# A change to a kernel

A Trainium2 kernel in raw Bass. Each change is traced through the code before it is run; then its result is given, and at the end why.

## The inputs

From the reference program:

~~~python
kernel_name = 'mk_recurrent_d2_jaxref_r8_e3ce61'
~~~

The reference program's inputs, by name, type and shape:

~~~text
L0_attn_x: float32 [16, 256, 128]
L0_attn_phazor: float32 [128, 2]
L0_attn_phazor_init: float32 [128, 2]
L0_attn_last_conv_re: float32 [128]
L0_attn_last_conv_im: float32 [128]
L0_ffn_router_w: float32 [128, 32]
L0_ffn_w_gate: float32 [32, 128, 96]
L0_ffn_w_up: float32 [32, 128, 96]
L0_ffn_w_down: float32 [32, 96, 128]
L0_ffn_sh_gate: float32 [128, 256]
L0_ffn_sh_up: float32 [128, 256]
L0_ffn_sh_down: float32 [256, 128]
L0_ffn_sh_gate_w: float32 [128, 1]
L1_attn_wq: float32 [128, 128]
L1_attn_bq: float32 [128]
L1_attn_wk: float32 [128, 128]
L1_attn_bk: float32 [128]
L1_attn_wv: float32 [128, 128]
L1_attn_bv: float32 [128]
L1_ffn_w_gate: float32 [8, 128]
L1_ffn_w_fc: float32 [8, 64, 128]
L1_ffn_w_proj: float32 [8, 128, 64]
~~~

## The kernel

This version passes the check below. Parts that the changes do not touch are left out, as marked.

~~~python
from contextlib import ExitStack
import concourse.bass as bass
from concourse import mybir
ALU = mybir.AluOpType
ACT = mybir.ActivationFunctionType
AX = mybir.AxisListType
F32 = mybir.dt.float32
BF16 = mybir.dt.bfloat16
I32 = mybir.dt.int32
U32 = mybir.dt.uint32
P = 128
SEQ = 256
NSEQ = 16
NT = NSEQ * SEQ // P
GT = 4
NG = NT // GT
GW = GT * P
E0, I0, TOP0 = 32, 96, 4
ISH = 256
E1, I1 = 8, 64
CH1 = E1 * I1 // P
NH = 2
HT = NT // NH
ST = -(-(HT * P * TOP0 + E0 * (P - 1)) // P // GT) * GT
SG = ST // GT
FSEQ = NSEQ // 2
VW = P + 1
NORM_AT = {-1: 3, 3: 4, 5: 5, 8: 6, 10: 7}
BATCHES = ((0, 2), (2, 2), (4, 1), (5, 1), (6, 1), (7, 1))
BT = 8
PRE, EARLY = 5, 2
EPS = 1e-5
SCALE = float(P) ** -0.5
class Chain:
    def __init__(self, eng, sem):
        self.eng, self.sem, self.n, self.base = eng, sem, 0, 0
    def mark(self, ins):
        self.n += 1
        ins.then_inc(self.sem, 1)
        return self.base + self.n
    def after(self, mark):
        self.eng.wait_ge(self.sem, mark)
    def link(self, ins):
        self.after(self.mark(ins))
    def link_beside(self, step, count):
        done = [0]
        def link(ins):
            m = self.mark(ins)
            if done[0] < count:
                step(done[0])
                done[0] += 1
            self.after(m)
        return link
def turned(b):
    return NORM_AT.get(b)
def summed(b):
    for ahead in (2, 1):
        if b >= 0 and turned(b + ahead) is not None:
            return 2 * turned(b + ahead) + 2 - ahead
    return None
def gated(b):
    if b == -1:
        return 0
    for k, (first, count) in enumerate(BATCHES[1:], 1):
        if turned(b - 2) == first + count - 1:
            return k
    return None
def batch_of(b):
    for k, (first, count) in enumerate(BATCHES):
        if first <= b // 2 < first + count:
            return k, b - 2 * first
def rsqrt_steps(nc, link, y, v, h):
    w = y.shape[-1]
    yi, vi, half, t = y.bitcast(I32), v.bitcast(I32), h[:, 0:w], h[:, w:2 * w]
    link(nc.vector.tensor_scalar(yi, vi, 1, None, ALU.logical_shift_right))
    nc.vector.tensor_scalar(half, v, -0.5, None, ALU.mult)
    link(nc.vector.tensor_scalar(yi, yi, -1.0, float(0x5F3759DF), ALU.mult, ALU.add))
    for _ in range(3):
        link(nc.vector.tensor_tensor(t, y, y, ALU.mult))
        link(nc.vector.tensor_tensor(t, t, half, ALU.mult))
        link(nc.vector.scalar_tensor_tensor(out=y, in0=t, scalar=1.5, in1=y, op0=ALU.add, op1=ALU.mult))
def build(nc, x, phazor, phazor_init, last_re, last_im, router_w, w_gate, w_up, w_down, sh_gate, sh_up,
          sh_down, sh_gate_w, wq, bq, wk, bk, wv, bv, w_gate1, w_fc, w_proj, out):
    slot_rows = [nc.dram_tensor(f"slot_rows{r}", [ST * P, P], F32, kind="Internal").ap() for r in range(NH)]
    expert_rows = [nc.dram_tensor(f"expert_rows{r}", [ST * P, P], F32, kind="Internal").ap() for r in range(NH)]
# ... lines 86 to 90 left out
    with ctx:
        def sb(name, shape, dt=F32):
            return ctx.enter_context(nc.sbuf_tensor(name, shape, dt))
        def sem(name):
            return ctx.enter_context(nc.semaphore(name))
        x_tok = sb("x_tok", [P, NT, P])
        xn_tok = sb("xn_tok", [P, NT, P])
        xnT = sb("xnT", [P, NT * P])
        sh_tok = sb("sh_tok", [P, NT, P])
        w_gu = sb("w_gu", [P, E0, 2 * I0])
# ... lines 101 to 105 left out
        ident = sb("ident", [P, P])
# ... lines 107 to 116 left out
        w1T = sb("w1T", [P, 2 * P + 2])
        fcT = sb("fcT", [P, CH1, P])
# ... lines 119 to 123 left out
        expert_sel = sb("expert_sel", [P, CH1, P], BF16)
# ... lines 125 to 173 left out
        gath = [buf[:, u * 2 * TOP0 * P:(u + 1) * 2 * TOP0 * P].rearrange("p (n d) -> p n d", d=P)
                for buf in (onehot[:].rearrange("p n e -> p (n e)"), route_tmp[:].rearrange("p a n -> p (a n)"))
                for u in range(2)]
        hg = [rows_4[:, 2 * u:2 * u + 2, :].rearrange("p a (b n) -> p (a b) n", n=SEQ) for u in range(2)]
        s_rec = tab_tmp
        xn1 = rec[:].rearrange("p c (a d) -> p (c a) d", d=P)
        f_sb = trig[:].rearrange("p a t -> p (a t)")[:, 0:2 * SEQ].rearrange("p (a d) -> p a d", d=P)
        f_act = out_cs[:].rearrange("p c (a d) -> p (c a) d", d=P)
        f_w = [sb(f"f_w{u}", [P, 2 * TOP0]) for u in range(2)]
        st1 = sb("st1", [P, 4, 6])
        mv1 = sb("mv1", [P, 4, 2])
        v1 = sb("v1", [P, 4])
        r1 = sb("r1", [P, 4])
        t1 = sb("t1", [P, 8])
        key_of = hs_h[0][:, 0, :]
        v_sb = w_gu[:].rearrange("p e n -> p (e n)")[:, 0:2 * VW].rearrange("p (a d) -> p a d", a=2)
        lg1 = sb("lg1", [P, NT, E1])
        g8, g8_i = top8[:, 0:BT, :], top8_i[:, 0:BT, :]
        g8_f = sb("g8_f", [P, BT, 2])
        gd = sb("gd", [P, BT])
        gth = sb("gth", [P, BT])
        gw2 = sb("gw2", [P, BT, 2])
        gates = sb("gates", [P, BT, E1])
        gates2 = sb("gates2", [P, BT, E1])
        gate_parts = sb("gate_parts", [P, BT, P // E1, E1], BF16)
        gT = [logits[:].rearrange("p t e -> p (t e)").bitcast(BF16)[:, u * BT * P:(u + 1) * BT * P]
              for u in range(2)]
        nmx = sb("nmx", [P, 2])
        den = sb("den", [P, 2])
        rden = sb("rden", [P, 2])
        pr = hs_h[1]
        pT = hs_t[1]
        mth = sb("mth", [P, SEQ])
        mg = sb("mg", [P, 2, P])
        o_sb = [sb(f"o_sb{u}", [P, 2, P]) for u in range(2)]
        bv_all, bv_rest = mth[0:3, 0:VW], mg[:].rearrange("p a d -> p (a d)")[0:3, 0:VW]
        bv_parts = o_sb[0][0:3, :, :].rearrange("p a d -> p (a d)").bitcast(BF16)[:, 0:3 * VW].rearrange("p (k d) -> p k d", k=3)
        fin = [raw_fc[:, 2 * u:2 * u + 2, :] for u in range(2)]
        ps = ctx.enter_context(nc.psum_tensor("ps", [P, 8, 512], F32))
        def bank(n, width=512):
            return ps[:, n, 0:width]
# ... lines 215 to 272 left out
        c_lg = sem("c_lg")
        c_lgs = sem("c_lgs")
        d_qk = sem("d_qk")
        d_v = sem("d_v")
        d_h = sem("d_h")
        d_qks = sem("d_qks")
        d_vs = sem("d_vs")
        d_hg = sem("d_hg")
# ... lines 281 to 284 left out
        d_gTs = sem("d_gTs")
        d_gb = sem("d_gb")
        d_hs = sem("d_hs")
        d_s = sem("d_s")
        d_nmx = sem("d_nmx")
        biases = sem("biases")
        parts_zero = sem("parts_zero")
        d_p = sem("d_p")
        d_pT = sem("d_pT")
        d_pTs = sem("d_pTs")
        d_o = sem("d_o")
        d_os = sem("d_os")
# ... lines 297 to 301 left out
        N_W = 12
        N_FILL = 6
        RANKS_AFTER, IDS_AFTER = 2, 4
        N = NH * SG
        def half_starts(n):
            return n % SG == 0
        def half_ends(n):
            return n % SG == SG - 1
        def turned_s(n):
            b = PRE - 1 + n // 2
            return b if n and n % 2 == 0 and b < NSEQ else None
        def norm_step(n):
            since = n - (NH * SG + 1 - 5 * FSEQ // 2)
            return (since // 5, since % 5) if since >= 0 else (0, -1)
        block = ctx.enter_context(nc.Block())
        @block.sync
        def _(sp):
# ... lines 319 to 346 left out
            for k in (1, 2):
                sp.dma_start(expert_sel[k * E1:(k + 1) * E1, :, :], expert_sel[0:E1, :, :]).then_inc(sel_in, 16)
            sp.wait_ge(zero_set, 1)
            for r in range(NH):
# ... lines 351 to 354 left out
                if r == 0:
                    sp.dma_start(w_gu[:, :, 0:I0], w_gate.rearrange("e h i -> h e i")).then_inc(we_in, 16)
                    sp.dma_start(w_gu[:, :, I0:2 * I0], w_up.rearrange("e h i -> h e i")).then_inc(we_in, 16)
                    sp.dma_start(w_dn[:].rearrange("i (e h) -> i e h", e=E0),
                                 w_down.rearrange("e i h -> i e h")).then_inc(we_in, 16)
            def store(r, it, slot):
                sp.wait_ge(e_out, r * SG + it + 1)
                sp.dma_start(expert_groups[r][bass.ds(it, 1), :, :].rearrange("a p n -> (a p) n"),
                             eo[slot]).then_inc(e_stored[slot], 16)
            def load(r, it, slot):
                if not (isinstance(it, int) and it < 4 and r == 0):
                    sp.wait_ge(e_xT, r * SG + it - 4 + 1)
                sp.dma_start(rows[slot], slot_groups[r][bass.ds(it, 1), :, :]
                             .rearrange("a p n -> (a p) n")).then_inc(rows_in[slot], 16)
            LAG = 7
# ... lines 370 to 382 left out
            def store_out(b, u):
                sp.wait_ge(d_fin, b + 1)
                sp.dma_start(out_rows[bass.ds(b, 1), :, :, :].rearrange("a p t d -> (a p) t d"),
                             fin[u]).then_inc(stored[u], 16)
# ... lines 387 to 393 left out
            for s in range(2):
                sp.wait_ge(stored[s], 16 * NSEQ // 2)
        @block.gpsimd
        def _(pool):
# ... lines 398 to 406 left out
            g.iota(iota_e[:], [[1, E0]], base=0, channel_multiplier=0,
                   allow_small_or_imprecise_dtypes=True).then_inc(pool_c, 1)
            g.iota(iota_t1[:], [[1, SEQ]], base=1, channel_multiplier=0,
                   allow_small_or_imprecise_dtypes=True).then_inc(pool_c, 1)
            g.iota(iota_p[:], [[1, 1]], base=0, channel_multiplier=1,
                   allow_small_or_imprecise_dtypes=True).then_inc(pool_c, 1)
            g.tensor_copy(ident_bf[:], ident[:]).then_inc(pool_c, 1)
            chain.link(g.memset(expert_sel[:], 1.0))
            chain.link(g.affine_select(out=expert_sel[:], in_=expert_sel[:], compare_op=ALU.is_ge, fill=0.0,
                                       base=0, pattern=[[P, CH1], [1, P]], channel_multiplier=-I1))
            g.affine_select(out=expert_sel[:], in_=expert_sel[:], compare_op=ALU.is_ge, fill=0.0,
                            base=I1 - 1, pattern=[[-P, CH1], [-1, P]], channel_multiplier=I1).then_inc(pool_c, 1)
            def scaled(dst, table, by):
                return g.tensor_scalar(dst, table, by, None, ALU.mult)
            def cmul(re, im, ar, ai, br, bi, t0, t1):
                scaled(re, ar, br)
                scaled(im, ai, br)
                scaled(t0, ai, bi)
                chain.link(scaled(t1, ar, bi))
                g.tensor_tensor(re, re, t0, ALU.subtract)
                return g.tensor_tensor(im, im, t1, ALU.add)
# ... lines 428 to 443 left out
            for r in range(NH):
                pool.wait_ge(filled[r], 16 * N_FILL)
                for t in range(HT):
                    if t in (0, GT):
                        pool.wait_ge(slots_ready, r * 2 + 1 + t // GT)
                    for k in range(TOP0):
                        n = (r * HT + t) * TOP0 + k
                        g.indirect_dma_start(
                            out=slot_rows[r], out_offset=bass.IndirectOffsetOnAxis(ap=slot_of[:, n:n + 1], axis=0),
                            in_=xn_tok[:, r * HT + t, :], in_offset=None).then_inc(sent[r], 16)
            for b in range(NSEQ):
                r = b // (NSEQ // NH)
# ... lines 456 to 466 left out
        def _(pe):
            pe.wait_ge(pool_c, 1)
            pe.wait_ge(rw_in, 32)
            def logits_of(it):
                pe.wait_ge(xT_sb, it + 1)
                if it >= 2:
                    pe.wait_ge(lg_sb, it - 1)
                for j in range(GT):
                    mm = pe.matmul(ps[:, 2 + it % 2, j * (E0 + 1):(j + 1) * (E0 + 1)],
                                   xnT[:, (it * GT + j) * P:(it * GT + j + 1) * P], rw[:], start=True, stop=True)
                mm.then_inc(lg_ps, 1)
            def ranks(r):
                pe.wait_ge(pool_c, 7)
                w = GT * E0
                for g in range(HT // GT):
                    pe.wait_ge(picked_ready, r * HT // GT + g + 1)
                    of = picked[:, g * GT * TOP0:(g + 1) * GT * TOP0, :].rearrange("p (t k) e -> p t k e", k=TOP0)
                    for to, rows_before in ((6, not_before), (7, ones_bf)):
                        for k in range(TOP0):
                            mm = pe.matmul(ps[:, to, g * w:(g + 1) * w], rows_before[:], of[:, :, k, :],
                                           start=(k == 0), stop=(k == TOP0 - 1))
                mm.then_inc(rank_ps, 1)
            def tile_ids(r):
                pe.wait_ge(ex_ready, r + 1)
                pe.transpose(ps[0:1, 7, 0:ST], tile_ex[0:ST, :], ident[0:ST, 0:ST]).then_inc(exT_row, 1)
            def turn_half(r):
                for it in range(r * NG // NH, (r + 1) * NG // NH):
                    pe.wait_ge(xn_ready, it + 1)
                    if it >= 2:
                        pe.wait_ge(xT_sb, it - 1)
                    for j in range(GT):
                        mm = pe.transpose(ps[:, it % 2, j * P:(j + 1) * P], xn_tok[:, it * GT + j, :], ident[:])
                    mm.then_inc(xT_ps, 1)
                    if it % (NG // NH):
                        logits_of(it - 1)
                logits_of((r + 1) * NG // NH - 1)
# ... lines 503 to 509 left out
            pe.matmul(ps[:, 2, 2 * P + 1:2 * P + 2], raw1[:, 1, :], bqk[:, 0:1], start=True,
                      stop=True).then_inc(wT_ps, 1)
            for j in range(CH1):
                last = pe.transpose(ps[:, 3, j * P:(j + 1) * P], raw_fc[:, j, :], ident[:])
# ... lines 514 to 520 left out
            pe.matmul(ps[0:3, 5, 2 * P:2 * P + 1], bqk[:, 0:1].to_broadcast([P, 3]), bqk[:, 1:2], start=True,
                      stop=True).then_inc(wT_ps, 1)
            tile_ids(0)
            pe.wait_ge(wT_sb, 4)
            def shared_in(it, u, first=False):
                if not first:
                    pe.wait_ge(sh_hid, it - 1)
                xg = xnT[:, bass.ds(it * SEQ, SEQ)]
                for c in range(2):
                    pe.matmul(ps[:, 2 * u, c * SEQ:(c + 1) * SEQ], shg[:, c * P:(c + 1) * P], xg,
                              start=True, stop=True)
                for c in range(2):
                    mm = pe.matmul(ps[:, 2 * u + 1, c * SEQ:(c + 1) * SEQ], shu[:, c * P:(c + 1) * P], xg,
                                   start=True, stop=True)
                mm.then_inc(sh_ps, 1)
            def shared_out(it, u):
                pe.wait_ge(sh_hid, it + 1)
                if not (isinstance(it, int) and it < 2):
                    pe.wait_ge(sh_done, it - 1)
                for j in range(2):
                    for c in range(2):
                        mm = pe.matmul(ps[:, 4 + u, j * P:(j + 1) * P], hs_h[u][:, c, j * P:(j + 1) * P],
                                       shd[:, c, :], start=(c == 0), stop=(c == 1))
                mm.then_inc(sh_dn, 1)
            def turn_s(b):
                pe.wait_ge(recurred, b + 1)
                if not (isinstance(b, int) and b == 0):
                    pe.wait_ge(s_tok, b)
                for j in range(2):
                    mm = pe.transpose(ps[:, 7, j * P:(j + 1) * P], s_rec[:, j * P:(j + 1) * P], ident[:])
                mm.then_inc(s_ps, 1)
            HS = NSEQ // NH
# ... lines 553 to 563 left out
            for it in range(HS, NSEQ):
# ... lines 565 to 570 left out
                if it == HS + IDS_AFTER:
                    tile_ids(1)
            pe.wait_ge(sh_done, NSEQ)
            pe.wait_ge(we_in, 48)
            pe.wait_ge(routed, NH)
            for b in range(EARLY, PRE):
                turn_s(b)
            def ids(at):
                _, v = nc.values_load_multi_w_load_instructions(
                    tile_expert[0:1, bass.ds(at, GT)], engines=[mybir.EngineType.PE], min_val=0, max_val=E0 - 1,
                    skip_runtime_bounds_check_because="VectorE clamps the ids to E0 - 1")
                return v
            def rows_T(n, slot, fills, first=False):
                pe.wait_ge(rows_in[slot], fills * 16)
                if not first:
                    pe.wait_ge(e_xTs, n)
                for j in range(GT):
                    mm = pe.transpose(ps[:, 0, j * P:(j + 1) * P], rows[slot][:, j * P:(j + 1) * P], ident[:])
                mm.then_inc(e_xT, 1)
            def act_T(n, u, first=False):
                pe.wait_ge(e_act, n + 1)
                if not first:
                    pe.wait_ge(e_aTs, n)
                for j in range(GT):
                    mm = pe.transpose(ps[0:I0, 5, j * P:(j + 1) * P], act[u][:, j, :], ident[:])
                mm.then_inc(e_aT, 1)
            def down(n, u, e, first=False):
                pe.wait_ge(e_aTs, n + 1)
                if not first:
                    pe.wait_ge(e_out, n)
                for j in range(GT):
                    mm = pe.matmul(ps[:, 6, j * P:(j + 1) * P], actT[u][:, j * P:(j + 1) * P],
                                   w_dn[:, bass.ds(e[j] * P, P)], start=True, stop=True)
                mm.then_inc(e_dn, 1)
            def gate_up(n, u, e, first=False):
                pe.wait_ge(e_xTs, n + 1)
                if not first:
                    pe.wait_ge(e_act, n - 1)
                for j in range(GT):
                    mm = pe.matmul(ps[:, 1 + 2 * u + j // 2, (j % 2) * 256:(j % 2) * 256 + 2 * I0],
                                   exT[u][:, j * P:(j + 1) * P],
                                   w_gu[:, bass.ds(e[j], 1), :].rearrange("p a n -> p (a n)"),
                                   start=True, stop=True)
                mm.then_inc(e_gu, 1)
            def turn_xn(p):
                pe.wait_ge(c_xn, p + 1)
                for j in range(4):
                    mm = pe.transpose(ps[:, 7, j * P:(j + 1) * P], xn1[:, j, :], ident[:])
                mm.then_inc(c_xnT, 1)
            def gate_logits(p):
                pe.wait_ge(c_xn_kept, p + 1)
                for j in range(4):
                    mm = pe.matmul(ps[:, 7, 2 * SEQ - (4 - j) * E1:2 * SEQ - (3 - j) * E1],
                                   xn_tok[:, p * 4 + j, :], g1T[:], start=True, stop=True)
                return mm
            def turn_between(p):
                if p:
                    pe.wait_ge(c_lgs, p)
                turn_xn(p)
            def logits_between(p):
                gate_logits(p).then_inc(c_lg, 1)
            def start_half(n):
                rows_T(n, n % 4, n // 4 + 1, n == 0)
                rows_T(n + 1, (n + 1) % 4, (n + 1) // 4 + 1)
                gate_up(n, n % 2, ids(n * GT), n == 0)
# ... lines 636 to 663 left out
            def expert_sum(b, u, first):
                pe.wait_ge(d_hs, b + 1)
                if not first:
                    pe.wait_ge(d_fin, b)
                for j in range(2):
                    for c in range(CH1):
                        mm = pe.matmul(ps[:, 3, j * P:(j + 1) * P], hg[u][:, c, j * P:(j + 1) * P], prT[:, c, :],
                                       start=(c == 0), stop=(c == CH1 - 1))
                mm.then_inc(d_moe, 1)
            def turn_gates(k):
                pe.wait_ge(d_gate, k + 1)
                for j in range(4 * BATCHES[k][1]):
                    mm = pe.matmul(ps[:, j // 4, (j % 4) * P:(j % 4 + 1) * P],
                                   gate_parts[:, j, :, :].rearrange("p a e -> p (a e)"), ident_bf[:],
                                   start=True, stop=True)
                mm.then_inc(d_gT, 1)
            pe.wait_ge(sel_in, 32)
            pe.wait_ge(biases, 2)
            for b in range(NSEQ):
                u = b % 2
                pe.wait_ge(c_xn_kept, b // 2 + 1)
                xT = xn_tok[:, b * 2:b * 2 + 2, :]
                if b:
                    pe.wait_ge(d_pTs, b)
                pe.matmul(ps[:, 2, 0:SEQ], w1T[:, 0:P], xT, start=True, stop=True).then_inc(d_qk, 1)
                if b:
                    pe.wait_ge(d_vs, b)
                if turned(b - 2) is not None:
                    gate_logits(turned(b - 2))
                for j in range(2):
                    pe.matmul(ps[:, 7, j * VW:(j + 1) * VW], ones_bf[:], bv_rows[:], start=True, stop=False)
                    mm = pe.matmul(ps[:, 7, j * VW:(j + 1) * VW], xT[:, j, :], w1T[:, P:P + VW],
                                   start=False, stop=True)
                mm.then_inc(d_v, 1)
                pe.wait_ge(d_qks, b + 1)
                if b:
                    pe.wait_ge(d_os, b)
                for j in range(2):
                    mm = pe.matmul(ps[:, 6, j * SEQ:(j + 1) * SEQ], key_of[:, j * P:(j + 1) * P], xT,
                                   start=True, stop=True)
                mm.then_inc(d_s, 1)
                if b:
                    pe.wait_ge(d_hg, b)
                for c in range(CH1):
                    mm = pe.matmul(ps[:, 4 + c // 2, (c % 2) * SEQ:(c % 2 + 1) * SEQ], fcT[:, c, :], xT,
                                   start=True, stop=True)
                mm.then_inc(d_h, 1)
                if b:
                    pe.wait_ge(d_hs, b)
                batch, place = batch_of(b)
                if place == 0:
                    turn_gates(batch)
                if turned(b - 1) is not None:
                    pe.wait_ge(d_vs, b + 1)
                    turn_xn(turned(b - 1))
                if b:
                    expert_sum(b - 1, 1 - u, b == 1)
                pe.wait_ge(d_p, b + 1)
                for k in range(2):
                    for j in range(2):
                        mm = pe.transpose(ps[:, 2, k * SEQ + j * P:k * SEQ + (j + 1) * P],
                                          pr[:, j, k * P:(k + 1) * P], ident[:])
                mm.then_inc(d_pT, 1)
                pe.wait_ge(d_gTs, batch + 1)
                for c in range(CH1):
                    mm = pe.matmul(ps[:, c // 2, (c % 2) * SEQ:(c % 2 + 1) * SEQ], expert_sel[:, c, :],
                                   gT[batch % 2][:, place * SEQ:(place + 1) * SEQ], start=True, stop=True)
                mm.then_inc(d_gb, 1)
                pe.wait_ge(d_pTs, b + 1)
                for j in range(2):
                    for k in range(2):
                        mm = pe.matmul(ps[:, 6, j * P:(j + 1) * P], pT[:, k, j * P:(j + 1) * P], v_sb[:, k, 0:P],
                                       start=(k == 0), stop=(k == 1))
                mm.then_inc(d_o, 1)
            expert_sum(NSEQ - 1, 1, False)
        @block.scalar
        def _(sc):
            a = nc.scalar
            chain = Chain(sc, act_link)
            sc.wait_ge(mag_ready, 1)
            sc.wait_ge(pool_c, 7)
            a.activation(cs[:, 4:5], cs[:, 3:4], ACT.Exp).then_inc(exp_ready, 1)
            a.activation(decay_t1[:], iota_t1[:], ACT.Exp, scale=cs[:, 3:4]).then_inc(exp_ready, 1)
            sc.wait_ge(exp_ready, 1)
            steps = iota_t1[:].rearrange("p (a t) -> p a t", a=1).to_broadcast([P, 2, SEQ])
            chain.link(a.activation(decay[:], steps, ACT.Identity, bias=cs[:, 4:5], scale=0.0))
            a.activation(decay[:, :, 0:1], steps[:, :, 0:1], ACT.Copy, scale=0.0).then_inc(decay_ready, 1)
            def copy_logits(it):
                sc.wait_ge(lg_ps, it + 1)
                a.copy(logits[:, it * GT:(it + 1) * GT, :].rearrange("p t e -> p (t e)"),
                       bank(2 + it % 2, GT * (E0 + 1))).then_inc(lg_sb, 1)
            def exp_top(r):
                sc.wait_ge(tw_in, r + 1)
                a.activation(tw[:], tw[:], ACT.Exp).then_inc(tw_exp, 1)
            def copy_half(r):
                for it in range(r * NG // NH, (r + 1) * NG // NH):
                    sc.wait_ge(xT_ps, it + 1)
                    a.copy(xnT[:, it * GW:(it + 1) * GW], bank(it % 2)).then_inc(xT_sb, 1)
                    if it % (NG // NH):
                        copy_logits(it - 1)
                copy_logits((r + 1) * NG // NH - 1)
                sc.wait_ge(lg_sb, (r + 1) * NG // NH)
                a.activation(sh_gate_t[:, r * HT:(r + 1) * HT], logits[:, r * HT:(r + 1) * HT, E0],
                             ACT.Sigmoid).then_inc(sh_gated, 1)
            copy_half(0)
            exp_top(0)
            sc.wait_ge(wT_ps, 4)
            a.copy(w1T[:], bank(2, 2 * P + 2)).then_inc(wT_sb, 1)
            a.copy(fcT[:].rearrange("p a b -> p (a b)"), bank(3)).then_inc(wT_sb, 1)
            a.copy(prT[:].rearrange("p a b -> p (a b)"), bank(4)).then_inc(wT_sb, 1)
            a.copy(g1T[:], bank(5, E1))
            a.copy(bv_all, ps[0:3, 5, P:P + VW]).then_inc(wT_sb, 1)
            def stage_s(it, u):
                sc.wait_ge(sh_ps, it + 1)
                if it >= 2:
                    sc.wait_ge(sh_hid, it - 1)
                a.activation(hs_t[u][:].rearrange("p a t -> p (a t)"), bank(2 * u), ACT.Silu).then_inc(sh_silu, 1)
            def copy_s(b):
                sc.wait_ge(s_ps, b + 1)
                a.copy(xnT[:, bass.ds(b * SEQ, SEQ)], ps[:, 7, 0:SEQ]).then_inc(s_tok, 1)
            for it in range(NSEQ):
                if it == NSEQ // NH:
# ... lines 786 to 793 left out
            def copy_xT(n, u):
                sc.wait_ge(e_xT, n + 1)
                if not (isinstance(n, int) and n < 2):
                    sc.wait_ge(e_gu, n - 1)
                a.copy(exT[u], bank(0)).then_inc(e_xTs, 1)
            def silu_gate(n, u):
                sc.wait_ge(e_gu, n + 1)
                if not (isinstance(n, int) and n < 2):
                    sc.wait_ge(e_act, n - 1)
                a.activation(sg[u][:].rearrange("p (a b) i -> p a b i", a=2),
                             ps[:, 1 + 2 * u:3 + 2 * u, :].rearrange("p a (b i) -> p a b i", b=2)[:, :, :, 0:I0],
                             ACT.Silu).then_inc(e_sg, 1)
            def copy_out(n, slot, rnd):
                sc.wait_ge(e_dn, n + 1)
                if not (isinstance(rnd, int) and rnd == 0):
                    sc.wait_ge(e_stored[slot], rnd * 16)
                a.copy(eo[slot], bank(6)).then_inc(e_out, 1)
            for r in range(NH):
                sc.wait_ge(filled[r], 16 * N_FILL)
            def copy_aT(n, u):
                sc.wait_ge(e_aT, n + 1)
                if not (isinstance(n, int) and n < 2):
                    sc.wait_ge(e_dn, n - 1)
                a.copy(actT[u][:], ps[0:I0, 5, :]).then_inc(e_aTs, 1)
            def silu_f(p):
                sc.wait_ge(c_f, 2 * p + 2)
                a.activation(f_act, f_sb, ACT.Silu).then_inc(c_fact, 1)
            def copy_xn(p):
                sc.wait_ge(c_xnT, p + 1)
                a.copy(xn_tok[:, bass.ds(p * 4, 4), :].rearrange("p a d -> p (a d)"), bank(7)).then_inc(c_xn_kept, 1)
            def copy_gate_logits(p):
                a.copy(lg1[:, bass.ds(p * 4, 4), :].rearrange("p a e -> p (a e)"),
                       ps[:, 7, 2 * SEQ - 4 * E1:2 * SEQ]).then_inc(c_lgs, 1)
            def logits_between(p, count):
                sc.wait_ge(c_lg, count)
                copy_gate_logits(p)
            def start_half(n):
                copy_xT(n, n % 2)
                copy_xT(n + 1, (n + 1) % 2)
                silu_gate(n, n % 2)
            def stage_e(n, turn=None, after=None):
# ... lines 835 to 845 left out
                if after is not None:
                    after()
            def tanh_gates(k):
                sc.wait_ge(d_gd, k + 1)
                a.activation(gth[:], gd[:], ACT.Tanh, scale=0.5).then_inc(d_gth, 1)
# ... lines 851 to 869 left out
            def tanh_f(p):
                sc.wait_ge(c_f, 2 * p + 2)
                a.activation(f_act, f_sb, ACT.Tanh, scale=0.5).then_inc(c_fact, 1)
            def tanh_moe(b, first):
                sc.wait_ge(d_moe, b + 1)
                if not first:
                    sc.wait_ge(d_fin, b)
                a.activation(mth[:], bank(3, SEQ), ACT.Tanh, scale=0.5).then_inc(d_mth, 1)
            def weigh_output(b, u):
                sc.wait_ge(d_rden, b + 1)
                sc.wait_ge(d_o, b + 1)
                if b >= 2:
                    sc.wait_ge(d_fin, b - 1)
                for j in range(2):
                    last = a.activation(o_sb[u][:, j, :], ps[:, 6, j * P:(j + 1) * P], ACT.Copy,
                                        scale=rden[:, j:j + 1])
                last.then_inc(d_os, 1)
            sc.wait_ge(biases, 2)
            for b in range(NSEQ):
                u = b % 2
                sc.wait_ge(d_qk, b + 1)
                if b:
                    sc.wait_ge(d_s, b)
                a.activation(key_of, ps[:, 2, 0:SEQ], ACT.Identity, bias=w1T[:, 2 * P + 1:2 * P + 2],
                             scale=-SCALE).then_inc(d_qks, 1)
                sc.wait_ge(d_v, b + 1)
                if b:
                    sc.wait_ge(d_o, b)
                if turned(b - 2) is not None:
                    copy_gate_logits(turned(b - 2))
                a.copy(v_sb, ps[:, 7, 0:2 * VW].rearrange("p (a d) -> p a d", a=2)).then_inc(d_vs, 1)
                sc.wait_ge(d_nmx, b + 1)
                for j in range(2):
                    last = a.activation(pr[:, j, :], pr[:, j, :], ACT.Exp,
                                        bias=nmx[:, j:j + 1], scale=-1.0, accum_out=den[:, j:j + 1])
                last.then_inc(d_p, 1)
                batch, place = batch_of(b)
                if place == 0:
                    sc.wait_ge(d_gT, batch + 1)
                    n = BATCHES[batch][1]
                    a.copy(gT[batch % 2][:, 0:n * 2 * SEQ],
                           ps[:, 0:n, :].rearrange("p a n -> p (a n)")).then_inc(d_gTs, 1)
                sc.wait_ge(d_h, b + 1)
                if b >= 2:
                    sc.wait_ge(d_moe, b - 1)
                a.activation(hg[u], ps[:, 4:6, :].rearrange("p a (b n) -> p (a b) n", b=2),
                             ACT.Gelu).then_inc(d_hg, 1)
                sc.wait_ge(d_pT, b + 1)
                a.copy(pT[:].rearrange("p a b -> p (a b)"), bank(2)).then_inc(d_pTs, 1)
                if b:
                    tanh_moe(b - 1, b == 1)
                if gated(b) is not None:
                    tanh_gates(gated(b))
                if turned(b + 1) is not None:
                    tanh_f(turned(b + 1))
                if turned(b - 1) is not None:
                    copy_xn(turned(b - 1))
                weigh_output(b, u)
            tanh_moe(NSEQ - 1, False)
        @block.vector
        def _(dve):
            v = nc.vector
            chain = Chain(dve, dve_link)
            link = chain.link
            v.memset(zeros[:, 0:GW], 0.0).then_inc(zero_set, 1)
            def row_stats(t):
                if t % GT == 0:
                    dve.wait_ge(x_in[t // GT], 16)
                return v.bn_stats(stats[:, t, :], x_tok[:, t, :])
            def norm0(r, beside=None):
                beside = beside or (lambda k: None)
# ... lines 941 to 1040 left out
            def shared_hidden(it):
                u = it % 2
                dve.wait_ge(sh_silu, it + 1)
                if it >= 2:
                    dve.wait_ge(sh_dn, it - 1)
                v.tensor_tensor(hs_h[u][:].rearrange("p a t -> p (a t)"), hs_t[u][:].rearrange("p a t -> p (a t)"),
                                bank(2 * u + 1), ALU.mult).then_inc(sh_hid, 1)
            def shared_gated(it):
                dve.wait_ge(sh_dn, it + 1)
                v.tensor_tensor(sh_tok[:, it * 2:it * 2 + 2, :],
                                ps[:, 4 + it % 2, 0:SEQ].rearrange("p (a d) -> p a d", a=2),
                                sh_gate_t[:, it * 2:it * 2 + 2].rearrange("p (n a) -> p n a", a=1)
                                .to_broadcast([P, 2, P]), ALU.mult).then_inc(sh_done, 1)
            def shared_step(it):
                shared_hidden(it)
                if it % HS:
                    shared_gated(it - 1)
            def twice(row):
                return row.rearrange("p (a t) -> p a t", a=1).to_broadcast([P, 2, SEQ])
# ... lines 1060 to 1093 left out
            HS = NSEQ // NH
# ... lines 1095 to 1120 left out
            def hidden(n, u):
                dve.wait_ge(e_sg, n + 1)
                if not (isinstance(n, int) and n < 2):
                    dve.wait_ge(e_aT, n - 1)
                v.tensor_tensor(act[u][:].rearrange("p (a b) i -> p a b i", a=2),
                                sg[u][:].rearrange("p (a b) i -> p a b i", a=2),
                                ps[:, 1 + 2 * u:3 + 2 * u, :].rearrange("p a (b i) -> p a b i", b=2)[:, :, :, I0:2 * I0],
                                ALU.mult).then_inc(e_act, 1)
# ... lines 1129 to 1143 left out
            def sum_experts(b):
                marks = []
                for n in range(2 * TOP0):
                    sum_step(b, n, marks)
            def row(b, j):
                return x_tok[:, b * 2 + j, :]
            def mix(p, tanh):
                dve.wait_ge(c_fact, p + 1)
                if tanh:
                    link(v.scalar_tensor_tensor(out=f_sb, in0=f_act, scalar=1.0, in1=f_sb, op0=ALU.add, op1=ALU.mult))
                dve.wait_ge(s_tok, NSEQ)
                link(v.tensor_tensor(f_sb, f_sb if tanh else f_act, xnT[:, p * 2 * SEQ:(p + 1) * 2 * SEQ]
                                     .rearrange("p (a d) -> p a d", d=P), ALU.mult))
                xb = x_tok[:, p * 4:(p + 1) * 4, :]
                link(v.scalar_tensor_tensor(out=xb, in0=f_sb, scalar=0.5 if tanh else 1.0, in1=xb,
                                            op0=ALU.mult, op1=ALU.add))
            def stats1(p):
                for j in range(4):
                    last = v.bn_stats(st1[:, j, :], row(p * 2, j))
                link(last)
                for j in range(4):
                    last = v.bn_aggr(mv1[:, j, :], st1[:, j, :])
                link(last)
            def rstd1(beside=None):
                marks = []
                lk = link if beside is None else chain.link_beside(lambda n: sum_step(beside, n, marks), 2 * TOP0)
                lk(v.tensor_scalar(v1[:], mv1[:, :, 1], EPS, None, ALU.add))
                rsqrt_steps(nc, lk, r1[:], v1[:], t1[:])
            def norm1(p):
                if p:
                    dve.wait_ge(c_xnT, p)
                for j in range(4):
                    last = v.tensor_scalar(xn1[:, j, :], row(p * 2, j), mv1[:, j, 0:1], r1[:, j:j + 1],
                                           ALU.subtract, ALU.mult)
                last.then_inc(c_xn, 1)
            def each(w, nt):
                return w.rearrange("p (t a) -> p t a", a=1).to_broadcast([P, nt, E1])
            def top_gates(k):
                first, count = BATCHES[k]
                nt = 4 * count
                dve.wait_ge(c_lgs, first + count)
                for t in range(nt):
                    last = v.max(g8[:, t, :], lg1[:, 4 * first + t, :])
                link(last)
                for t in range(nt):
                    last = v.max_index(g8_i[:, t, :], g8[:, t, :], lg1[:, 4 * first + t, :])
                link(last)
                v.tensor_tensor(gd[:, 0:nt], g8[:, 0:nt, 0], g8[:, 0:nt, 1], ALU.subtract).then_inc(d_gd, 1)
                link(v.tensor_copy(g8_f[:, 0:nt, :], g8_i[:, 0:nt, 0:2]))
            def make_gates(k):
                nt = 4 * BATCHES[k][1]
                experts = iota_e[:, 0:E1].rearrange("p (a e) -> p a e", a=1).to_broadcast([P, nt, E1])
                ga, gb, pa = gates[:, 0:nt, :], gates2[:, 0:nt, :], gate_parts[:, 0:nt, :, :]
                v.tensor_tensor(ga, experts, each(g8_f[:, 0:nt, 0], nt), ALU.is_equal)
                link(v.tensor_tensor(gb, experts, each(g8_f[:, 0:nt, 1], nt), ALU.is_equal))
                dve.wait_ge(d_gth, k + 1)
                v.tensor_scalar(gw2[:, 0:nt, 0], gth[:, 0:nt], 0.5, 0.5, ALU.mult, ALU.add)
                link(v.tensor_scalar(gw2[:, 0:nt, 1], gth[:, 0:nt], -0.5, 0.5, ALU.mult, ALU.add))
                v.tensor_tensor(ga, ga, each(gw2[:, 0:nt, 0], nt), ALU.mult)
                link(v.tensor_tensor(gb, gb, each(gw2[:, 0:nt, 1], nt), ALU.mult))
                link(v.tensor_tensor(ga, ga, gb, ALU.add))
                if k:
                    dve.wait_ge(d_gT, k)
                else:
                    dve.wait_ge(parts_zero, 1)
                with nc.allow_low_precision("three bfloat16 parts hold a float32 exactly"):
                    link(v.tensor_copy(pa[:, :, 0, :], ga))
                    link(v.tensor_tensor(ga, ga, pa[:, :, 0, :], ALU.subtract))
                    link(v.tensor_copy(pa[:, :, 1, :], ga))
                    v.tensor_tensor(pa[:, :, 2, :], ga, pa[:, :, 1, :], ALU.subtract).then_inc(d_gate, 1)
# ... lines 1214 to 1236 left out
            rstd1()
            norm1(FSEQ // 2 - 1)
            def finish(b, u, first, used):
                dve.wait_ge(d_mth, b + 1)
                link(v.scalar_tensor_tensor(out=mg[:].rearrange("p a d -> p (a d)"), in0=mth[:], scalar=1.0,
                                            in1=bank(3, SEQ), op0=ALU.add, op1=ALU.mult))
                dve.wait_ge(d_os, b + 1)
                link(v.tensor_tensor(mg[:], mg[:], o_sb[u][:], ALU.mult))
                if not first:
                    dve.wait_ge(stored[u], 16 * used)
                v.scalar_tensor_tensor(out=fin[u], in0=mg[:], scalar=0.5, in1=x_tok[:, bass.ds(b * 2, 2), :],
                                       op0=ALU.mult, op1=ALU.add).then_inc(d_fin, 1)
            for b in range(NSEQ):
                u = b % 2
                dve.wait_ge(d_s, b + 1)
                dve.wait_ge(d_vs, b + 1)
                for j in range(2):
                    last = v.tensor_scalar(pr[:, j, :], ps[:, 6, j * SEQ:(j + 1) * SEQ], v_sb[:, j, P:VW], None,
                                           ALU.add, ALU.min, accum_out=nmx[:, j:j + 1])
                last.then_inc(d_nmx, 1)
                if gated(b - 1) is not None:
                    make_gates(gated(b - 1))
                if turned(b) is not None:
                    stats1(turned(b))
                if gated(b) is not None:
                    top_gates(gated(b))
                if turned(b) is not None:
                    rstd1(summed(b))
                elif summed(b) is not None:
                    sum_experts(summed(b))
                dve.wait_ge(d_p, b + 1)
                if b:
                    dve.wait_ge(d_os, b)
                v.reciprocal(rden[:], den[:]).then_inc(d_rden, 1)
                def gate_hidden():
                    dve.wait_ge(d_gb, b + 1)
                    dve.wait_ge(d_hg, b + 1)
                    v.tensor_tensor(hg[u], hg[u], ps[:, 0:2, :].rearrange("p a (b n) -> p (a b) n", b=2),
                                    ALU.mult).then_inc(d_hs, 1)
                    if b:
                        finish(b - 1, 1 - u, b <= 2, (b - 1) // 2)
                gate_hidden()
                if turned(b) is not None:
                    norm1(turned(b))
                if turned(b + 1) is not None:
                    mix(turned(b + 1), True)
            finish(NSEQ - 1, 1, False, NSEQ // 2 - 1)
_INS = ['L0_attn_x', 'L0_attn_phazor', 'L0_attn_phazor_init', 'L0_attn_last_conv_re', 'L0_attn_last_conv_im',
        'L0_ffn_router_w', 'L0_ffn_w_gate', 'L0_ffn_w_up', 'L0_ffn_w_down', 'L0_ffn_sh_gate', 'L0_ffn_sh_up',
        'L0_ffn_sh_down', 'L0_ffn_sh_gate_w', 'L1_attn_wq', 'L1_attn_bq', 'L1_attn_wk', 'L1_attn_bk',
        'L1_attn_wv', 'L1_attn_bv', 'L1_ffn_w_gate', 'L1_ffn_w_fc', 'L1_ffn_w_proj']
_OUTS = [((NSEQ, SEQ, P), 'float32')]
def kernel(**inputs):
    import numpy as _np
# ... lines 1291 to 1295 left out
    for name in _INS:
        a = _np.ascontiguousarray(inputs[name])
        arrays[f"in_{name}_dram"] = a
        args.append(nc.dram_tensor(f"in_{name}_dram", a.shape, _mybir.dt.from_np(a.dtype), kind="ExternalInput").ap())
    for i, (shape, dtype) in enumerate(_OUTS):
        dt = _mybir.dt.from_np(_np.dtype(dtype))
        args.append(nc.dram_tensor(f"out_{i}_dram", shape, dt, kind="ExternalOutput").ap())
# ... lines 1303 to 1307 left out
~~~

## The check

Each version is built for the chip and then run in the instruction-level simulator with its race detector on. The run must end, and the outputs must be finite and agree with the reference within bounds. A version can fail by a data race, a semaphore race, a deadlock, NaN or inf, wrong values, a read of memory that it has not written, or a refusal by the build. The simulator fills memory that was never written with NaN and refuses most reads of bytes that still belong to an earlier tile.

## Change 1, to the kernel above

~~~diff
--- before.py
+++ after.py
@@ -186,7 +186,8 @@
         r1 = sb("r1", [P, 4])
         t1 = sb("t1", [P, 8])
         key_of = hs_h[0][:, 0, :]
-        v_sb = w_gu[:].rearrange("p e n -> p (e n)")[:, 0:2 * VW].rearrange("p (a d) -> p a d", a=2)
+        v_sb = [w_gu[:].rearrange("p e n -> p (e n)")[:, u * 2 * VW:(u + 1) * 2 * VW].rearrange("p (a d) -> p a d", a=2)
+                for u in range(2)]
         lg1 = sb("lg1", [P, NT, E1])
         g8, g8_i = top8[:, 0:BT, :], top8_i[:, 0:BT, :]
         g8_f = sb("g8_f", [P, BT, 2])
@@ -679,62 +680,83 @@
                 mm.then_inc(d_gT, 1)
             pe.wait_ge(sel_in, 32)
             pe.wait_ge(biases, 2)
-            for b in range(NSEQ):
-                u = b % 2
+            def turned_rows(b):
+                return xn_tok[:, b * 2:b * 2 + 2, :]
+            def project(b):
                 pe.wait_ge(c_xn_kept, b // 2 + 1)
-                xT = xn_tok[:, b * 2:b * 2 + 2, :]
                 if b:
-                    pe.wait_ge(d_pTs, b)
-                pe.matmul(ps[:, 2, 0:SEQ], w1T[:, 0:P], xT, start=True, stop=True).then_inc(d_qk, 1)
+                    pe.wait_ge(d_nmx, b)
+                pe.matmul(ps[:, 6, 0:SEQ], w1T[:, 0:P], turned_rows(b), start=True, stop=True).then_inc(d_qk, 1)
+            def values(b):
                 if b:
                     pe.wait_ge(d_vs, b)
-                if turned(b - 2) is not None:
-                    gate_logits(turned(b - 2))
                 for j in range(2):
                     pe.matmul(ps[:, 7, j * VW:(j + 1) * VW], ones_bf[:], bv_rows[:], start=True, stop=False)
-                    mm = pe.matmul(ps[:, 7, j * VW:(j + 1) * VW], xT[:, j, :], w1T[:, P:P + VW],
+                    mm = pe.matmul(ps[:, 7, j * VW:(j + 1) * VW], turned_rows(b)[:, j, :], w1T[:, P:P + VW],
                                    start=False, stop=True)
                 mm.then_inc(d_v, 1)
+            def scores(b):
                 pe.wait_ge(d_qks, b + 1)
-                if b:
-                    pe.wait_ge(d_os, b)
                 for j in range(2):
-                    mm = pe.matmul(ps[:, 6, j * SEQ:(j + 1) * SEQ], key_of[:, j * P:(j + 1) * P], xT,
+                    mm = pe.matmul(ps[:, 6, j * SEQ:(j + 1) * SEQ], key_of[:, j * P:(j + 1) * P], turned_rows(b),
                                    start=True, stop=True)
                 mm.then_inc(d_s, 1)
+            def hidden_of(b):
                 if b:
                     pe.wait_ge(d_hg, b)
                 for c in range(CH1):
-                    mm = pe.matmul(ps[:, 4 + c // 2, (c % 2) * SEQ:(c % 2 + 1) * SEQ], fcT[:, c, :], xT,
+                    mm = pe.matmul(ps[:, 4 + c // 2, (c % 2) * SEQ:(c % 2 + 1) * SEQ], fcT[:, c, :], turned_rows(b),
                                    start=True, stop=True)
                 mm.then_inc(d_h, 1)
+            def turn_shares(b):
+                pe.wait_ge(d_p, b + 1)
+                if b:
+                    pe.wait_ge(d_os, b)
+                for k in range(2):
+                    for j in range(2):
+                        mm = pe.transpose(ps[:, 2, k * SEQ + j * P:k * SEQ + (j + 1) * P],
+                                          pr[:, j, k * P:(k + 1) * P], ident[:])
+                mm.then_inc(d_pT, 1)
+            def spread_gates(b, batch, place):
+                pe.wait_ge(d_gTs, batch + 1)
+                for c in range(CH1):
+                    mm = pe.matmul(ps[:, c // 2, (c % 2) * SEQ:(c % 2 + 1) * SEQ], expert_sel[:, c, :],
+                                   gT[batch % 2][:, place * SEQ:(place + 1) * SEQ], start=True, stop=True)
+                mm.then_inc(d_gb, 1)
+            def output(b, u):
+                pe.wait_ge(d_pTs, b + 1)
+                for j in range(2):
+                    for k in range(2):
+                        mm = pe.matmul(ps[:, 2, j * P:(j + 1) * P], pT[:, k, j * P:(j + 1) * P],
+                                       v_sb[u][:, k, 0:P], start=(k == 0), stop=(k == 1))
+                mm.then_inc(d_o, 1)
+            project(0)
+            values(0)
+            scores(0)
+            for b in range(NSEQ):
+                u = b % 2
+                hidden_of(b)
                 if b:
                     pe.wait_ge(d_hs, b)
                 batch, place = batch_of(b)
                 if place == 0:
                     turn_gates(batch)
-                if turned(b - 1) is not None:
-                    pe.wait_ge(d_vs, b + 1)
-                    turn_xn(turned(b - 1))
+                if b + 1 < NSEQ:
+                    project(b + 1)
+                if turned(b - 2) is not None:
+                    gate_logits(turned(b - 2)).then_inc(c_lg, 1)
                 if b:
                     expert_sum(b - 1, 1 - u, b == 1)
-                pe.wait_ge(d_p, b + 1)
-                for k in range(2):
-                    for j in range(2):
-                        mm = pe.transpose(ps[:, 2, k * SEQ + j * P:k * SEQ + (j + 1) * P],
-                                          pr[:, j, k * P:(k + 1) * P], ident[:])
-                mm.then_inc(d_pT, 1)
-                pe.wait_ge(d_gTs, batch + 1)
-                for c in range(CH1):
-                    mm = pe.matmul(ps[:, c // 2, (c % 2) * SEQ:(c % 2 + 1) * SEQ], expert_sel[:, c, :],
-                                   gT[batch % 2][:, place * SEQ:(place + 1) * SEQ], start=True, stop=True)
-                mm.then_inc(d_gb, 1)
-                pe.wait_ge(d_pTs, b + 1)
-                for j in range(2):
-                    for k in range(2):
-                        mm = pe.matmul(ps[:, 6, j * P:(j + 1) * P], pT[:, k, j * P:(j + 1) * P], v_sb[:, k, 0:P],
-                                       start=(k == 0), stop=(k == 1))
-                mm.then_inc(d_o, 1)
+                if b + 1 < NSEQ:
+                    values(b + 1)
+                turn_shares(b)
+                if b + 1 < NSEQ:
+                    scores(b + 1)
+                if turned(b - 1) is not None:
+                    pe.wait_ge(d_vs, b + 2)
+                    turn_xn(turned(b - 1))
+                spread_gates(b, batch, place)
+                output(b, u)
             expert_sum(NSEQ - 1, 1, False)
         @block.scalar
         def _(sc):
@@ -881,23 +903,25 @@
                 if b >= 2:
                     sc.wait_ge(d_fin, b - 1)
                 for j in range(2):
-                    last = a.activation(o_sb[u][:, j, :], ps[:, 6, j * P:(j + 1) * P], ACT.Copy,
+                    last = a.activation(o_sb[u][:, j, :], ps[:, 2, j * P:(j + 1) * P], ACT.Copy,
                                         scale=rden[:, j:j + 1])
                 last.then_inc(d_os, 1)
             sc.wait_ge(biases, 2)
-            for b in range(NSEQ):
-                u = b % 2
+            def shift_projected(b):
                 sc.wait_ge(d_qk, b + 1)
                 if b:
                     sc.wait_ge(d_s, b)
-                a.activation(key_of, ps[:, 2, 0:SEQ], ACT.Identity, bias=w1T[:, 2 * P + 1:2 * P + 2],
+                a.activation(key_of, ps[:, 6, 0:SEQ], ACT.Identity, bias=w1T[:, 2 * P + 1:2 * P + 2],
                              scale=-SCALE).then_inc(d_qks, 1)
+            def keep_values(b, u):
                 sc.wait_ge(d_v, b + 1)
-                if b:
-                    sc.wait_ge(d_o, b)
-                if turned(b - 2) is not None:
-                    copy_gate_logits(turned(b - 2))
-                a.copy(v_sb, ps[:, 7, 0:2 * VW].rearrange("p (a d) -> p a d", a=2)).then_inc(d_vs, 1)
+                if b >= 2:
+                    sc.wait_ge(d_o, b - 1)
+                a.copy(v_sb[u], ps[:, 7, 0:2 * VW].rearrange("p (a d) -> p a d", a=2)).then_inc(d_vs, 1)
+            shift_projected(0)
+            keep_values(0, 0)
+            for b in range(NSEQ):
+                u = b % 2
                 sc.wait_ge(d_nmx, b + 1)
                 for j in range(2):
                     last = a.activation(pr[:, j, :], pr[:, j, :], ACT.Exp,
@@ -909,17 +933,23 @@
                     n = BATCHES[batch][1]
                     a.copy(gT[batch % 2][:, 0:n * 2 * SEQ],
                            ps[:, 0:n, :].rearrange("p a n -> p (a n)")).then_inc(d_gTs, 1)
+                if b + 1 < NSEQ:
+                    shift_projected(b + 1)
                 sc.wait_ge(d_h, b + 1)
                 if b >= 2:
                     sc.wait_ge(d_moe, b - 1)
                 a.activation(hg[u], ps[:, 4:6, :].rearrange("p a (b n) -> p (a b) n", b=2),
                              ACT.Gelu).then_inc(d_hg, 1)
+                if turned(b - 2) is not None:
+                    logits_between(turned(b - 2), turned(b - 2) + 1)
+                if b + 1 < NSEQ:
+                    keep_values(b + 1, 1 - u)
                 sc.wait_ge(d_pT, b + 1)
                 a.copy(pT[:].rearrange("p a b -> p (a b)"), bank(2)).then_inc(d_pTs, 1)
                 if b:
                     tanh_moe(b - 1, b == 1)
-                if gated(b) is not None:
-                    tanh_gates(gated(b))
+                if b and gated(b - 1) is not None:
+                    tanh_gates(gated(b - 1))
                 if turned(b + 1) is not None:
                     tanh_f(turned(b + 1))
                 if turned(b - 1) is not None:
@@ -1246,21 +1276,24 @@
                     dve.wait_ge(stored[u], 16 * used)
                 v.scalar_tensor_tensor(out=fin[u], in0=mg[:], scalar=0.5, in1=x_tok[:, bass.ds(b * 2, 2), :],
                                        op0=ALU.mult, op1=ALU.add).then_inc(d_fin, 1)
-            for b in range(NSEQ):
-                u = b % 2
+            def least(b, u):
                 dve.wait_ge(d_s, b + 1)
                 dve.wait_ge(d_vs, b + 1)
                 for j in range(2):
-                    last = v.tensor_scalar(pr[:, j, :], ps[:, 6, j * SEQ:(j + 1) * SEQ], v_sb[:, j, P:VW], None,
+                    last = v.tensor_scalar(pr[:, j, :], ps[:, 6, j * SEQ:(j + 1) * SEQ], v_sb[u][:, j, P:VW], None,
                                            ALU.add, ALU.min, accum_out=nmx[:, j:j + 1])
                 last.then_inc(d_nmx, 1)
-                if gated(b - 1) is not None:
-                    make_gates(gated(b - 1))
+            def gate_hidden(b, u):
+                dve.wait_ge(d_gb, b + 1)
+                dve.wait_ge(d_hg, b + 1)
+                v.tensor_tensor(hg[u], hg[u], ps[:, 0:2, :].rearrange("p a (b n) -> p (a b) n", b=2),
+                                ALU.mult).then_inc(d_hs, 1)
+            make_gates(0)
+            least(0, 0)
+            for b in range(NSEQ):
+                u = b % 2
                 if turned(b) is not None:
                     stats1(turned(b))
-                if gated(b) is not None:
-                    top_gates(gated(b))
-                if turned(b) is not None:
                     rstd1(summed(b))
                 elif summed(b) is not None:
                     sum_experts(summed(b))
@@ -1268,14 +1301,15 @@
                 if b:
                     dve.wait_ge(d_os, b)
                 v.reciprocal(rden[:], den[:]).then_inc(d_rden, 1)
-                def gate_hidden():
-                    dve.wait_ge(d_gb, b + 1)
-                    dve.wait_ge(d_hg, b + 1)
-                    v.tensor_tensor(hg[u], hg[u], ps[:, 0:2, :].rearrange("p a (b n) -> p (a b) n", b=2),
-                                    ALU.mult).then_inc(d_hs, 1)
-                    if b:
-                        finish(b - 1, 1 - u, b <= 2, (b - 1) // 2)
-                gate_hidden()
+                if b + 1 < NSEQ:
+                    least(b + 1, 1 - u)
+                if b and gated(b - 1) is not None:
+                    make_gates(gated(b - 1))
+                gate_hidden(b, u)
+                if b:
+                    finish(b - 1, 1 - u, b <= 2, (b - 1) // 2)
+                if gated(b) is not None:
+                    top_gates(gated(b))
                 if turned(b) is not None:
                     norm1(turned(b))
                 if turned(b + 1) is not None:
~~~

### Trace

1. Hunks in order.
 - `v_sb` becomes two views of `w_gu` (columns 0:258 and 258:516).
 - PE: the loop is split into functions. `project` moves from bank 2 to bank 6 and runs one trip ahead. `values` (bank 7) and `scores` (bank 6) also run ahead. `output` moves from bank 6 to bank 2. `gate_logits` now increments `c_lg`.
 - ACT: `weigh_output` reads bank 2, `shift_projected` reads bank 6, `keep_values` fills `v_sb[u]`, `logits_between` replaces `copy_gate_logits`, and `tanh_gates` comes one trip later.
 - DVE: `least` runs one trip ahead, and `make_gates` and `top_gates` move.

2. `v_sb`: does the new half overrun or clash? A `w_gu` row holds 32*192 = 6144 elements, so 516 fits. `keep_values(b+1, 1-u)` waits `d_o >= b` for b+1 >= 2, which means output(b-1), the last PE reader of that half, is done. The DVE reader `least(b-1)` precedes `d_nmx` b, which ACT awaited for its Exp. `v_sb[1]` is first written by `keep_values(1, 1)`, before `least(1)` waits `d_vs >= 2`. Gate_up's weight reads precede `d_v` on the PE. Closed.

3. Bank 6 in steady state, b = 4. `project(5)` waits `d_nmx >= 5`, so `least(4)` has finished reading. `shift_projected(5)` waits `d_qk >= 6` and `d_s >= 5`, so `key_of` is free. `scores(5)` waits `d_qks >= 6`, and `least(5)` waits `d_s >= 6`. `pr` is rewritten by `least(5)` only after scores(5), which is queued on PE behind `turn_shares(4)`; the Trainium skill's tensor engine page states that matmuls complete in program order. Closed.

4. Bank 2: `turn_shares(b)` waits `d_p` b+1 and `d_os` b, so `weigh_output(b-1)` has read. `output(b)` waits `d_pTs >= b+1`, after the `pT` copy. `pT` is rewritten only after ACT's earlier `weigh_output` waited `d_o`. Closed by those waits.

5. Bank 6 on the first trip: who read it last before `project(0)`? `copy_out` on ACT: `a.copy(eo[slot], bank(6)).then_inc(e_out, 1)`. The old first write of bank 6 in this phase was `scores(0)`, behind `d_qks >= 1`; ACT increments that after every copy_out in its FIFO. The new `project(0)` waits only `c_xn_kept >= 1`, with `sel_in` and `biases` before it. The branch for b is not taken, so there is no `d_nmx` wait.
 - Does `c_xn_kept >= 1` imply `e_out >= N`? Pair 0 is normalised during the expert phase (NORM_AT starts with pair 3 at -1, so pairs 0 to 2 precede the loop), and `turn_between(p)` waits `c_lgs >= p` for p = 1, 2 there. Copy 0 is therefore well before the last copy_out.
 - `down(n)` waits `e_out >= n`, so the last down, n = N-1, proves only that copy N-2 is done. Its own copy is unprotected.
 - `biases` is raised in lines left out (split_biases), as is the tail of the PE expert loop. No printed wait orders project(0) after copy_out(N-1). This is a probable write against read on bank 6.

6. Bank 7 with gate logits, b = 1, where `turned(-1)` is 3. PE runs project(2), then `gate_logits(3)` into columns 480:512 with `c_lg`, then expert_sum(0), then `values(2)` into columns 0:258 of the same bank.
 - ACT trip 1, after the Gelu, runs `logits_between(3, 4)`, which reads columns 480:512 of bank 7 once `c_lg >= 4`. Pairs 0 to 2 supply 3, so the count is met exactly by this call.
 - Is values(2) held until that read finishes? It waits `d_vs >= 2`, which `keep_values(1, 1)` supplied in ACT trip 0, before the copy. `expert_sum(0)` waits `d_hs >= 1` and, being first, no `d_fin`. `project(2)` waits `d_nmx >= 2`. None follows ACT's copy of trip 1, and `c_lgs` is awaited nowhere on this PE path.
 - Old code let the PE write both and ACT read both after `d_v`, and the next PE write waited `d_vs`, which followed the logits copy on ACT. That order is lost.
 - The bytes are disjoint, but the PSUM page says that two engines in one bank and quadrant collide even at disjoint columns, with a PE write against an ACT read named. All 128 partitions are used, so the quadrants coincide. The same recurs at b = 5, 7, 10 and 12.

7. Bank 7 and `turn_xn`: at b it waits `d_vs >= b+2`, so the values(b+1) copy is finished. In trip b+1 `gate_logits` waits `c_xn_kept`, which closes copy_xn's read before values(b+2). Closed.

8. Deadlock check. `make_gates(k)` runs at DVE trips 2, 6, 8, 11, 13, and `turn_gates(k)` is needed at PE trips 4, 8, 10, 12, 14. make_gates(3) at trip 8 waits `d_gT >= 3`, which PE gives at the head of trip 8 after `d_gate >= 3` (made at 6) and `d_hs >= 8`. ACT's `tanh_gates` at those trips needs `d_pT`, whose PE predecessors need `d_hs` b from the previous trip. `scores(b+1)` comes after `turn_shares(b)`, whose `d_p` comes before ACT's waits. `project(14)` at trip 13 needs `c_xn_kept >= 8`, given at ACT trip 11. No cycle.

9. `den` and `nmx`: `least(b+1)` rewrites `nmx` after DVE waited `d_p >= b+1`. Exp(b+1) rewrites `den` after `d_nmx` b+2, which is queued behind the reciprocal on the FIFO Vector queue. `gd`, written by top_gates(k) at the end of one trip, is read by tanh one trip later, and `make_gates` waits `d_gth`. Last trip, b = 15: the `b + 1 < NSEQ` guards agree on all three engines. Operands are legal: ACT reads PSUM, and PE writes stay inside one bank.

10. Weighing. The printed lines leave bank 7 unordered between PE's values(b+1) and ACT's gate logits copy on five trips, and bank 6 unordered at project(0) against the final copy_out unless a left-out line orders it. The bank 6 case would overlap real bytes and is met first; the bank 7 case rests on fully printed lines but needs the checker to count same-bank accesses. Values and progress otherwise hold. The forecast is a data race.

Verdict before the run: it fails with a data race (chance of passing: 17 in 100).

### Result

The version failed with a data race.

~~~text
PsumBankConflict: PSUM bank conflict (core 0): Activation READ(ps) and the earlier PE WRITE(ps) both use PSUM bank 7, partitions 0-31, and nothing orders them: the earlier instruction is PE instruction #1158 and engine Activation is only synchronized with PE instructions through #1148.
Prior Instruction I-6102 :  PE Matmult out=[dt.float32@ps_set+3584:[[4096, 128], [1, 129]]] in=[dt.float32@w1T_set+128:[[258, 128], [1, 129]], dt.float32@xn_tok_set+512:[[4096, 128], [1, 128]]] start_tensor_calc=False stop_tensor_calc=True tile_size=(128, 128) tile_position=(0, 0) 
Current Instruction I-7558 : ACT TensorCopy wait:S[c_lg]>=4 out=[dt.float32@lg1_set+96:[[256, 128], [1, 32]]] in=[dt.float32@ps_set+4064:[[4096, 128], [1, 32]]]  update:S[c_lgs]++1
~~~

## Trying a fix

Step 6 found this: PE #1158, the w1T value matmul of values(2) into bank 7, lacks an order against ACT's gate logits copy at element 4064 - 3584 = 480, waiting `c_lg` >= 4. ACT knows PE only through #1148. values(b + 1) must wait for that copy's `c_lgs`.

~~~diff
--- before.py
+++ after.py
@@ -749,4 +749,6 @@
                     expert_sum(b - 1, 1 - u, b == 1)
                 if b + 1 < NSEQ:
+                    if turned(b - 2) is not None:
+                        pe.wait_ge(c_lgs, turned(b - 2) + 1)
                     values(b + 1)
                 turn_shares(b)
~~~

The waits for 4 to 8 at b = 1, 5, 7, 10 and 12 put every copy before the next bank 7 write. In trip b ACT reaches each copy using `d_qk`, `d_s`, `d_h`, `c_lg` and, at b = 10 and 12, `d_gT`, all raised earlier on the PE, plus `d_moe` of an earlier trip and `d_nmx` >= b+1, which `project(b + 1)` has already awaited, so no cycle appears. The project(0) concern of step 5 was not the reported conflict, and left-out lines likely order it. A later hidden race is the main risk. Chance of passing: 85 in 100.

The patched version passed the check.

The run confirms that the `c_lgs` waits order the copies, and that the values 4 to 8 are reached without a deadlock; the patched version was not run on a chip. The patch cures the fault. It gives up the chance for `values(b + 1)` and the PE work behind it to run before ACT's copy on those five trips. That left-out lines order `project(0)` was a guess, and the pass does not show which do.

## Why change 1 failed

The deciding rule is from the Trainium skill's PSUM page: two engines may not use one bank and quadrant at once, even at disjoint columns. That page measures wrong reads and an error, so a chip whose accesses overlapped would be harmed (not run). In the first kernel `copy_gate_logits` stood after `sc.wait_ge(d_v, b + 1)` and before the `d_vs` increment, which protected it on both sides.

The trace in hindsight. Step 6 decided it: it named pair 3 at b = 1, `values(2)` held only by `d_vs >= 2`, and the collision at disjoint columns. The message confirms all but the `d_vs` wait, which is read from the printed code.

Step 10 is false in "is met first", said of bank 6: `project(0)` comes before trip 1, and the run reported bank 7. Step 5's "probable write against read on bank 6" is not borne out, since the patched version keeps the same `project(0)` and passes. It rested on the left-out lines around `biases` and the end of the expert loop, so what orders it is not shown, and the pass settles it for the simulator only.

The pass also bears out step 8's absence of a deadlock, here with the new waits added.

To carry over. When two PE writes that shared one PSUM bank and one consumer wait get separate semaphores, check that the reader of the first either waits for the second or holds it back, as in this repair, even where their columns are disjoint.
